# A change to a kernel

A Trainium2 kernel in raw Bass. Each change is traced through the code before it is run; then its result is given, and at the end why.

## The inputs

The reference program's inputs, by name, type and shape:

~~~text
x: float32 [8, 256, 512]
ctx_2048: float32 [8, 256, 512]
mask_BxSxS2_ff0: float32 [8, 256, 256]
g_xattn: float32 [1]
g_ffn: float32 [1]
L0_xattn_wq: float32 [512, 512]
L0_xattn_bq: float32 [512]
L0_xattn_wk: float32 [512, 512]
L0_xattn_bk: float32 [512]
L0_xattn_wv: float32 [512, 512]
L0_xattn_bv: float32 [512]
L0_xattn_wo: float32 [512, 512]
L0_xattn_bo: float32 [512]
L0_ffn_w_gate: float32 [1408, 512]
L0_ffn_w_up: float32 [1408, 512]
L0_ffn_w_down: float32 [512, 1408]
L0_ffn_up_reorder_index: int32 [512]
L0_ffn_down_reorder_index: int32 [1408]
~~~

## The kernel

This version passes the check below. Parts that the changes do not touch are left out, as marked.

~~~python
from collections import namedtuple
from contextlib import ExitStack
import concourse.bass as bass
from concourse import mybir
F32 = mybir.dt.float32
BF16 = mybir.dt.bfloat16
FP16 = mybir.dt.float16
ALU = mybir.AluOpType
ACT = mybir.ActivationFunctionType
AX = mybir.AxisListType
P = 128
ROUND = 1.5 * 2.0**23
# ... lines 13 to 15 left out
EPS_LN = 1e-5
SLOTS = 16
LEAD = 12
# ... lines 19 to 32 stand in the diff
        return
    eng.wait_ge(sem, count)
def need_alone(eng, passed, *waits):
# ... lines 36 to 39 left out
def build(nc, x, ctx_in, mask, g_xattn, g_ffn, wq, bq, wk, bk, wv, bv, wo, bo,
          w_gate, w_up, w_down, up_index, down_index, out):
    NB, N, C = x.shape
# ... lines 43 to 46 left out
    NT = N // P
# ... lines 48 to 53 left out
    CHUNKS = [(0, 512), (512, 512), (1024, I - 1024)]
    NCH = len(CHUNKS)
# ... lines 56 to 58 left out
    with ExitStack() as stack:
        def sb(name, shape, dt=F32):
            return stack.enter_context(nc.sbuf_tensor(name, shape, dt))
# ... lines 62 to 98 left out
        sx_row = sb("sx_row", [P, N])
# ... lines 100 to 111 left out
        probT = sb("probT", [P, 4, LC, N])
        oT = sb("oT", [P, HG, N])
        rows = sb("rows", [P, NT, C])
        os_ = sb("os", [P, 3, NT])
        x2 = sb("x2", [P, NT, C])
# ... lines 117 to 122 stand in the diff
        var2_last = sb("var2_last", [P, 2, NT])
        x2s_last = sb("x2s_last", [P, 6, NT])
        ts_last = sb("ts_last", [P, 5, NT])
        q8_last = sb("q8_last", [P, NT * I], BF16)
        x2T = sb("x2T", [P, CC, N], BF16)
        gate = sb("gate", [P, 2, 512])
        up = sb("up", [P, 2, 512])
# ... lines 130 to 146 left out
        wg_scale, wu_scale = wgu_scale[:, 0, :], wgu_scale[:, 1, :]
        bank = [stack.enter_context(nc.psum_tensor(f"bank_{n}", [P, 512], F32))
                for n in ("h0", "h1", "h2", "h3", "o", "a", "g", "u")]
        HEAD_BANK, O_BANK, A_BANK, G_BANK, U_BANK = bank[0:4], bank[4], bank[5], bank[6], bank[7]
# ... lines 151 to 166 left out
        consts_zero consts pow_const bias_ready tanh_ready w8_scaled w8_rounded w8_ints pro_turned pro_out
        wo_bc wo_scale_ready wf_scaled wf_mag wf_lifted wf_sum wf_ready wf_turned wf_out
        x_stats x_moments x_neg_mean x_var x_centred x_plus_ready x_scaled x_rounded x_ints xT_ready sx_ps
# ... lines 170 to 176 stand in the diff
        s_last = {n: sem(n + "_last") for n in names[names.index("oqT_ps"):names.index("stored")]}
        block = stack.enter_context(nc.Block())
        def k_bank(W, hf):
            return A_BANK if hf == 0 else O_BANK if W else G_BANK
# ... lines 181 to 188 left out
        ints8 = rows[:, :, :].rearrange("p t c -> p (t c)").bitcast(BF16)
# ... lines 190 to 229 left out
        def _(sp):
# ... lines 231 to 245 left out
            def blocks(b):
# ... lines 247 to 278 left out
                def t_turn(slot):
                    t, k = slot // NCH, slot % NCH
                    off, w = CHUNKS[k]
# ... lines 282 to 290 left out
            def steady_step_order(k):
                k.o_turn(0); k.o_turn(1); k.x_turn(0); k.x_turn(1); k.x2_turn(0); k.x2_turn(1); k.x_load(0); k.t_turn(0)
                k.t_turn(1); k.t_turn(2); k.ctx_load(0); k.t_turn(3); k.t_turn(4); k.t_turn(5); k.mask_load(0)
# ... lines 294 to 303 left out
        def _(pool):
# ... lines 305 to 331 left out
            def blocks(b, par, A, OLD, D, W):
# ... lines 333 to 336 left out
                def load(slot):
                    k = (b * SLOTS + slot) // 2 + 2
                    if 4 <= k < W_UNITS:
                        pool.wait_ge(s["wf_ready"], k - 3)
                        load_unit(k)
                def x_var(slot):
                    need_alone(pool, (s["pow_const"], 1), (s["x_moments"], b + 1))
                    pool.tensor_scalar(ve[:, :], mv[:, :, 1], EPS_LN, None, ALU.add).then_inc(s["x_var"], 1)
                    pool.wait_ge(s["x_var"], 2 * b + 1)
                    pool.tensor_tensor(rstd[:, :], ve[:, :], neg_half[:, :], ALU.pow).then_inc(s["x_var"], 1)
                def x2_add(slot):
                    need(pool, s["stored"], 16 * B2)
                    for t in range(NT):
                        pool.wait_ge(f["y_scaled"], 2 * B2 + t + 1)
                        pool.tensor_tensor(x2[:, t, :], rows[:, t, :], x_plus[:, par, t, :], ALU.add).then_inc(f["x2_ready"], 1)
                def x2_var(slot):
                    need_alone(pool, (s["pow_const"], 1), (f["x2_moments"], d - 1))
                    pool.tensor_scalar(ve2[:, :], mv2[:, :, 1], EPS_LN, None, ALU.add).then_inc(f["x2_var"], 1)
                    pool.wait_ge(f["x2_var"], 2 * B2 + 1)
                    pool.tensor_tensor(rstd2[:, :], ve2[:, :], neg_half[:, :], ALU.pow).then_inc(f["x2_var"], 1)
                def x_plus_bias(slot):
# ... lines 358 to 360 left out
                    need(pool, f["x2_ready"], 2 * (d - 1))
# ... lines 362 to 364 left out
                def up_scale(slot):
                    c = slot - 6
                    off, w = CHUNKS[c % NCH]
                    pool.wait_ge(f["u_ready"], 1 + 6 * B2 + c + 1)
                    pool.tensor_tensor(up[:, c % 2, 0:w], up[:, c % 2, 0:w], wu_scale[:, off:off + w], ALU.mult).then_inc(f["u_scaled"], 1)
# ... lines 370 to 379 stand in the diff
                    t = (slot - 13) // 2
                    pool.wait_ge(f["y2_ready"], 1 + 2 * B2 + t + 1)
                    pool.tensor_tensor(x2[:, t, :], x2[:, t, :], y2[:, :], ALU.add).then_inc(f["out_ready"], 1)
                def out_store(slot):
                    pool.wait_ge(f["out_ready"], 1 + 2 * (d - 1))
                    pool.dma_start(out[bass.ds(b - 2, 1)].rearrange("o (t p) c -> p (o t) c", p=P), x2[:, :, :]).then_inc(s["stored"], 16)
# ... lines 386 to 403 stand in the diff
                steady_step_order(blocks(b, b % 2, True, True, True, False))
            tail_order(blocks(NB, 0, False, True, True, False), blocks(NB + 1, 1, False, False, True, False))
        @block.scalar
        def _(act):
            act.dma_start(index[:, :], down_index.rearrange("(c p) -> p c", p=P), allow_slow_non_contiguous=True).then_inc(s["index_loaded"], 16)
            for name in ("tT_out_act", "u_ready"):
                act.sem_inc(s[name], 1)
                act.sem_inc(s_last[name], 1)
            def round8(name, n):
                act.wait_ge(s["w8_scaled"], 3 * (n + 1))
                for c in range(CC):
                    ins = act.activation(raw8[name][:, c, :], raw8[name][:, c, :], ACT.Identity, bias=ROUND, scale=w8_r[:, n, c:c + 1])
# ... lines 416 to 444 left out
            def blocks(b, par, A, NEW, OLD, D, W):
# ... lines 446 to 451 left out
                def mag_t(t, k):
                    act.wait_ge(f["t_scaled"], 8 * B2 + 4 * t + 4)
                    off, w = CHUNKS[k]
# ... lines 455 to 465 left out
                def k_out(hf):
                    act.wait_ge(s["k_ps"], 2 * b + hf + 1)
                    need(act, s["scored"], 16 * (b - 1))
                    for o in range(2):
                        ins = act.activation(kf[:, par, 2 * hf + o, :], k_bank(W, hf)[:, o * L:(o + 1) * L], ACT.Identity,
                                             bias=bk_col[:, 2 * hf + o:2 * hf + o + 1])
                    ins.then_inc(s["k_ready"], 1)
                def pro_round_q(slot):
                    round8("q", 0)
                def unit_mag_0(slot):
                    mag_unit(0)
                def gate_tanhs(slot):
                    act.wait_ge(s["small_loaded"], 64)
                    act.activation(tgate[:, :], gates[:, :], ACT.Tanh).then_inc(s["tanh_ready"], 1)
                    act.wait_ge(s["tanh_ready"], 1)
                    act.activation(tgate_half[:, :], tgate[:, 1:2], ACT.Copy, scale=0.5).then_inc(s["tanh_ready"], 1)
                    act.wait_ge(s["tanh_ready"], 2)
                def pro_round_o(slot):
                    round8("o", 1)
                def wo_scaled(slot):
                    act.wait_ge(s["wo_bc"], 1)
                    act.activation(wo_scale[:, :], O_BANK[:, :], ACT.Copy, scale=tgate[:, 0:1]).then_inc(s["wo_scale_ready"], 1)
                def oqT_high(slot):
                    act.wait_ge(f["oqT_ps"], d - 1)
                    if not OLD:
                        act.wait_ge(s["q_ps"], 2 * NB)
                    act.wait_ge(f["d_ps"], 1 + 2 * B2)
                    act.activation(turned[:, 2 * N:4 * N], U_BANK[:, :], ACT.Identity, bias=-ROUND).then_inc(f["oq_out_act"], 1)
                def k_out_1(slot):
                    k_out(1)
                def x_int(slot):
                    for t in range(NT):
                        act.wait_ge(s["x_rounded"], 2 * b + t + 1)
                        act.activation(x_ints(b)[:, t, :], centred(b)[:, t, :], ACT.Identity, bias=-ROUND).then_inc(s["x_ints"], 1)
                def o_int(slot):
                    for t in range(NT):
                        act.wait_ge(s["o_rounded"], 2 * (b - 2) + t + 1)
                        act.activation(ints_o[:, t, :], rows[:, t, :], ACT.Identity, bias=-ROUND).then_inc(s["o_ints"], 1)
                def tT_high(slot):
# ... lines 505 to 510 left out
                    act.activation(turned[:, 8 * P:IC * P], half(U_BANK)[:, 0:(IC - 8) * P], ACT.Copy).then_inc(f["tT_out_act"], 1)
                def up_copy(slot):
                    c = slot - 6
                    t, w = c // NCH, CHUNKS[c % NCH][1]
                    act.wait_ge(f["u_ps"], 1 + 6 * B2 + c + 1)
                    act.wait_ge(f["t_ready"], 1 + 6 * B2 + max(c - 1, 0))
                    act.activation(up[:, c % 2, 0:w], U_BANK[:, 0:w], ACT.Copy, scale=x2s[:, 5, t:t + 1]).then_inc(f["u_ready"], 1)
                def t_mag_0(slot):
                    mag_t((slot - 10) // 2, 0)
                def t_mag_1(slot):
                    mag_t((slot - 10) // 2, 1)
                def t_mag_2(slot):
                    mag_t((slot - 11) // 2, 2)
                def head_exp(slot):
# ... lines 525 to 531 left out
                    for t in range(NT):
                        ins = act.activation(prob_of[slot4][:, t, :], prob_of[slot4][:, t, :], ACT.Exp,
                                             bias=neg_max[:, slot4, t:t + 1], scale=-1.0,
                                             accum_out=row_sum[:, hb, t * H + h:t * H + h + 1])
                    ins.then_inc(s["exped"], 1)
                def head_probT(slot):
                    n = 16 * b + slot - LEAD
                    act.wait_ge(s["turned_ps"], n)
                    need(act, s["pv_done"], 4 * b + (slot - 17) // 4 + 1)
                    act.activation(probT[:, (slot + 3) % 4, :, :].rearrange("p a b -> p (a b)"),
                                   HEAD_BANK[(slot + 3) % 4][:, :], ACT.Copy).then_inc(s["turned_out"], 1)
                def group_oT(slot):
                    g = slot // 4
                    act.wait_ge(s["pv_done"], 4 * (b - 1) + g + 1)
                    need(act, s["o_ps"], 2 * (b - 1))
                    act.activation(oT[:, g, :], O_BANK[:, 0:N], ACT.Copy).then_inc(s["oT_ready"], 1)
                def o_round(slot):
                    act.wait_ge(s["o_scaled"], 4 * b)
                    for t in range(NT):
                        act.activation(rows[:, t, :], rows[:, t, :], ACT.Identity, bias=ROUND,
                                       scale=os_[:, 2, t:t + 1]).then_inc(s["o_rounded"], 1)
                def k_out_0(slot):
                    k_out(0)
                def x_centre(slot):
                    act.wait_ge(s["x_neg_mean"], b + 1)
                    for t in range(NT):
                        ins = act.activation(centred(b)[:, t, :], x_in[:, t, :], ACT.Identity, bias=neg_mean[:, t:t + 1])
                    ins.then_inc(s["x_centred"], 1)
                def x_round(slot):
                    act.wait_ge(s["x_scaled"], 5 * b + 5)
# ... lines 562 to 567 stand in the diff
                    mag_x2(1)
                def q_high(slot):
                    hf = slot - 7
                    act.wait_ge(s["q_scaled"], 2 * b + hf + 1)
                    for o in range(2):
                        ins = act.activation(qf[:, par, 2 * hf + o, :], qf[:, par, 2 * hf + o, :], ACT.Identity,
                                             bias=bq_col[:, 2 * hf + o:2 * hf + o + 1])
                    ins.then_inc(s["q_ready"], 1)
                def gate_tanh(slot):
                    c = slot - 6
                    w = CHUNKS[c % NCH][1]
                    act.wait_ge(f["g_ready"], 1 + 6 * B2 + c + 1)
                    act.wait_ge(f["t_ready"], 1 + 6 * B2 + c)
                    act.activation(th[:, 0:w], gate[:, c % 2, 0:w], ACT.Tanh, scale=0.5).then_inc(f["tanh_done"], 1)
                def unit_copy(slot):
                    for k in W and copied_unit(SLOTS * b + slot) or []:
                        copy_unit(k)
                def unit_mag(slot):
                    for k in W and lifted_unit(SLOTS * b + slot) or []:
                        mag_unit(k)
# ... lines 588 to 636 stand in the diff
                steady_step_order(blocks(b, b % 2, True, True, True, True, False))
            tail_order(blocks(NB, 0, False, False, True, True, False), blocks(NB + 1, 1, False, False, False, True, False))
        @block.tensor
        def _(pe):
            for name in ("d_ps", "tT_ps", "u_ps"):
# ... lines 642 to 912 left out
            def steady_step_order(k):
# ... lines 914 to 942 left out
        def _(dve):
# ... lines 944 to 1003 left out
            def blocks(b, par, A, NEW, OLD, D, W):
# ... lines 1005 to 1027 left out
                def t_chunk(c):
# ... lines 1029 to 1033 left out
                    dve.scalar_tensor_tensor(t_sb[t][:, off:off + w], th[:, 0:w], 1.0, up[:, c % 2, 0:w], ALU.add,
                                             ALU.mult).then_inc(f["t_ready"], 1)
# ... lines 1036 to 1054 left out
                def pro_o(slot):
                    pro_evac("o")
                def x_stats(slot):
# ... lines 1058 to 1060 left out
                    ins.then_inc(s["x_stats"], 1)
# ... lines 1062 to 1066 left out
                    dve.tensor_scalar(neg_mean[:, :], mv[:, :, 0], -1.0, None, ALU.mult).then_inc(s["x_neg_mean"], 1)
                def oqT_low(slot):
                    dve.wait_ge(f["oqT_ps"], d - 1)
# ... lines 1070 to 1072 left out
                    dve.tensor_scalar(turned[:, 0:2 * N], G_BANK[:, :], ROUND, None, ALU.subtract).then_inc(f["oq_out_dve"], 1)
                def head_mask(slot):
# ... lines 1075 to 1085 left out
                def x2T_copy(slot):
                    n = 16 * b + slot - LEAD
                    dve.wait_ge(f["x2T_ps"], d - 1)
                    if not OLD:
# ... lines 1090 to 1098 stand in the diff
                    if t == 0:
                        dve.wait_ge(s["q_ps"], at_most(2 * (b + 1), 2 * NB))
                    else:
                        dve.wait_ge(f["d_ps"], 1 + 2 * B2 + 1)
                    dve.tensor_copy(turned[:, 0:8 * P], half(G_BANK)).then_inc(f["tT_out_dve"], 1)
                def v_evac(slot):
                    v_out(slot - 11)
                def o_norm(slot):
# ... lines 1107 to 1111 left out
                    dve.wait_ge(s["o_ps"], 2 * (b - 1) + t + 1)
                    dve.tensor_tensor(rows[:, t, :].rearrange("p (h d) -> p h d", h=H),
                                      (A_BANK, U_BANK if A and not W else O_BANK)[t][:, :].rearrange("p (h d) -> p h d", h=H),
                                      rinv[:, t * H:(t + 1) * H].unsqueeze(2).to_broadcast([P, H, Dh]), ALU.mult).then_inc(s["o_normed"], 1)
                def o_max(slot):
                    t = slot - 14
                    dve.wait_ge(s["o_normed"], 2 * (b - 1) + t + 1)
                    dve.tensor_reduce(os_[:, 0, t:t + 1], rows[:, t, :], AX.X, ALU.max, apply_absolute_value=True).then_inc(s["o_scaled"], 1)
                def o_scales(slot):
                    dve.wait_ge(s["o_scaled"], 4 * b - 2)
                    dve.tensor_scalar(os_[:, 1, :], os_[:, 0, :], 1.0 / 127.0, EPS_Q, ALU.mult, ALU.max).then_inc(s["o_scaled"], 1)
                    dve.wait_ge(s["o_scaled"], 4 * b - 1)
                    dve.reciprocal(os_[:, 2, :], os_[:, 1, :]).then_inc(s["o_scaled"], 1)
                def gate_scale(slot):
                    c = slot - 6
                    t, (off, w) = c // NCH, CHUNKS[c % NCH]
                    dve.wait_ge(f["g_ps"], 6 * B2 + c + 1)
# ... lines 1129 to 1138 stand in the diff
                def unit_scale(slot):
                    for k in W and scaled_unit(SLOTS * b + slot) or []:
                        scale_unit(k)
                def q_scale_1(slot):
                    q_scale(1)
                def t_mul(slot):
                    t_chunk(slot - 7)
                def y_scale(slot):
                    for t, bk_ in enumerate((U_BANK, G_BANK)):
                        dve.wait_ge(f["y_ps"], 2 * B2 + t + 1)
                        dve.scalar_tensor_tensor(rows[:, t, :], bk_[:, :], os_[:, 1, t:t + 1], wo_scale[:, :], ALU.mult,
                                                 ALU.mult).then_inc(f["y_scaled"], 1)
                    if not OLD:
                        dve.wait_ge(s["x_plus_ready"], NB)
                        dve.wait_ge(s["x_centred"], NB)
                        for t in range(NT):
                            dve.wait_ge(f["y_scaled"], 2 * B2 + t + 1)
                            dve.tensor_tensor(x2[:, t, :], rows[:, t, :], x_plus[:, par, t, :], ALU.add).then_inc(f["x2_ready"], 1)
                def x_scales(slot):
                    dve.wait_ge(s["x_centred"], b + 1)
                    dve.wait_ge(s["x_var"], 2 * b + 2)
                    dve.tensor_reduce(xs[:, 0, :], centred(b), AX.X, ALU.max, apply_absolute_value=True).then_inc(s["x_scaled"], 1)
                    dve.wait_ge(s["x_scaled"], 5 * b + 1)
                    dve.tensor_tensor(xs[:, 1, :], xs[:, 0, :], rstd[:, :], ALU.mult).then_inc(s["x_scaled"], 1)
                    dve.wait_ge(s["x_scaled"], 5 * b + 2)
                    dve.tensor_scalar(xs[:, 2, :], xs[:, 1, :], 1.0 / 127.0, EPS_Q, ALU.mult, ALU.max).then_inc(s["x_scaled"], 1)
                    dve.wait_ge(s["x_scaled"], 5 * b + 3)
                    need(dve, s["sx_ps"], b)
                    dve.reciprocal(xs[:, 3, :], xs[:, 2, :])
                    dve.tensor_scalar(xs[:, 1, :], xs[:, 2, :], ISD, None, ALU.mult).then_inc(s["x_scaled"], 1)
                    dve.wait_ge(s["x_scaled"], 5 * b + 4)
                    dve.tensor_tensor(xs[:, 4, :], xs[:, 3, :], rstd[:, :], ALU.mult).then_inc(s["x_scaled"], 1)
                def x2_stats(slot):
                    dve.wait_ge(f["x2_ready"], 2 * (d - 1))
                    for t in range(NT):
                        ins = dve.bn_stats(stats2[:, t, :], x2[:, t, :])
                    ins.then_inc(f["x2_stats"], 1)
                    need_alone(dve, (s["consts"], 3), (f["x2_stats"], d - 1))
# ... lines 1177 to 1187 stand in the diff
                    dve.wait_ge(f["x2_scaled"], 5 * B2 + 1)
                    dve.tensor_scalar(x2s[:, 1, :], x2s[:, 0, :], 1.0 / 448.0, None, ALU.mult).then_inc(f["x2_scaled"], 1)
                    dve.tensor_scalar(x2s[:, 2, :], x2s[:, 0, :], 1.0 / 448.0 / TWO20, None, ALU.mult).then_inc(f["x2_scaled"], 1)
                    dve.wait_ge(f["x2_scaled"], 5 * B2 + 3)
                    dve.reciprocal(x2s[:, 3:5, :], x2s[:, 1:3, :]).then_inc(f["x2_scaled"], 1)
                    dve.wait_ge(f["x2_var"], 2 * (d - 1))
                    dve.tensor_tensor(x2s[:, 5, :], x2s[:, 1, :], rstd2[:, :], ALU.mult).then_inc(f["x2_scaled"], 1)
                def bias_scale(slot):
                    dve.wait_ge(s["small_loaded"], 64)
                    dve.tensor_scalar(bq_col[:, :], bq_col[:, :], ISD, None, ALU.mult).then_inc(s["bias_ready"], 1)
                    dve.wait_ge(s["row_loaded"], 32)
                    dve.wait_ge(s["tanh_ready"], 1)
                    dve.tensor_scalar(bo_row[:, :], bo_row[:, :], tgate[:, 0:1], None, ALU.mult).then_inc(s["bias_ready"], 1)
                def x2_sum_0(slot):
                    sum_fp8(f, *x2_job(0))
                def x2_sub_0(slot):
                    sub_fp8(f, *x2_job(0))
                def x2_sum_1(slot):
                    sum_fp8(f, *x2_job(1))
                def x2_sub_1(slot):
                    sub_fp8(f, *x2_job(1))
                def t_sum_0(slot):
                    sum_fp8(f, *t_job((slot - 10) // 2, 0))
                def t_sum_1(slot):
                    sum_fp8(f, *t_job((slot - 10) // 2, 1))
                def t_sub_0(slot):
                    sub_fp8(f, *t_job((slot - 10) // 2, 0))
                def t_sub_1(slot):
                    sub_fp8(f, *t_job((slot - 10) // 2, 1))
                def t_sum_2(slot):
                    sum_fp8(f, *t_job((slot - 11) // 2, 2))
                def t_sub_2(slot):
                    sub_fp8(f, *t_job((slot - 11) // 2, 2))
                def t_mul_last(slot):
                    t_chunk(NT * NCH - 1)
                def q_scale_0(slot):
                    q_scale(0)
                def t_scales(slot):
# ... lines 1226 to 1230 left out
                    dve.tensor_scalar(ts_[:, 1, t:t + 1], ts_[:, 0, t:t + 1], 1.0 / 448.0, None, ALU.mult).then_inc(f["t_scaled"], 1)
                    dve.tensor_scalar(ts_[:, 2, t:t + 1], ts_[:, 0, t:t + 1], 1.0 / 448.0 / TWO20, None, ALU.mult).then_inc(f["t_scaled"], 1)
                    dve.wait_ge(f["t_scaled"], k0 + 3)
                    dve.reciprocal(ts_[:, 3:5, t:t + 1], ts_[:, 1:3, t:t + 1]).then_inc(f["t_scaled"], 1)
                def y2_scale(slot):
# ... lines 1236 to 1238 left out
                    if t == 0 and not OLD:
                        dve.wait_ge(s["out_ready"], 1 + 2 * (NB - 1))
                    dve.scalar_tensor_tensor(y2[:, :], G_BANK[:, :], ts_[:, 1, t:t + 1], wd_scale[:, :], ALU.mult,
                                             ALU.mult).then_inc(f["y2_ready"], 1)
                    if not OLD:
                        dve.wait_ge(f["y2_ready"], 1 + 2 * B2 + t + 1)
# ... lines 1245 to 1273 stand in the diff
                k.v_evac(11); k.head_mask(11); k.t_mul(11); k.t_sum_2(11); k.t_sub_1(10); k.t_mul_last(11)
                k.t_sub_2(11); k.t_scales(11); k.v_evac(12); k.head_mask(12); k.head_mask(13); k.head_mask(14)
                k.t_sum_0(12); k.t_sum_1(12); k.t_sub_0(12); k.head_mask(15); k.t_sub_1(12); k.t_sum_2(13)
                k.y2_scale(13); k.t_sub_2(13); k.o_norm(14); k.o_norm(15); k.o_max(14); k.o_max(15); k.o_scales(15)
# ... lines 1278 to 1289 stand in the diff
                e.t_mul(10); e.gate_scale(11); k.t_sub_0(12); e.t_scales(9); k.t_sum_1(12); k.t_sum_2(13); e.t_mul(11)
                k.t_sub_1(12); e.t_sum_0(10); e.t_mul_last(11); e.t_sub_0(10); e.t_sum_1(10); k.t_sub_2(13)
                k.y2_scale(13); e.t_sum_2(11); e.t_scales(11); e.t_sub_1(10); e.t_sub_2(11); e.t_sum_0(12)
                k.y2_scale(15); e.t_sub_0(12); e.tT_low(12); e.t_sum_1(12); e.t_sum_2(13); e.t_sub_1(12); e.t_sub_2(13)
                e.y2_scale(13); e.tT_low(14); e.y2_scale(15)
            first_step_order(blocks(0, 0, True, True, False, False, True))
            second_step_order(blocks(1, 1, True, True, True, False, True))
            for b in range(2, NB):
                steady_step_order(blocks(b, b % 2, True, True, True, True, False))
# ... lines 1299 to 1325 left out
~~~

## The check

Each version is built for the chip and then run in the instruction-level simulator with its race detector on. The run must end, and the outputs must be finite and agree with the reference within bounds. A version can fail by a data race, a semaphore race, a deadlock, NaN or inf, wrong values, a read of memory that it has not written, or a refusal by the build. The simulator fills memory that was never written with NaN and refuses most reads of bytes that still belong to an earlier tile. The race detector takes semaphore waits and drains, with what follows from them, as order. Queue order serves between TensorE's matmuls and transposes, except in the row-tile case below; on another engine it does not order a compute instruction's write after an earlier compute instruction's read, whatever the distance. It also counts as data races, when nothing orders them, two engines on one PSUM bank and 32-partition quadrant, reads included; two matmuls from different row tiles of one tiling mode into one bank and quadrant; and two Pool instructions in which different Q7 cores both read or both write the same 16 partitions, the cores being counted from each operand's start partition. A wait on an engine's compute instruction covers its earlier compute instructions. Most reads of SBUF or PSUM bytes last written under another tensor's name are refused, padding included.

## Change 1, to the kernel above

~~~diff
--- before.py
+++ after.py
@@ -19,14 +19,14 @@
 SpBlocks = namedtuple('SpBlocks', """x_load ctx_load mask_load x_turn o_turn x2_turn t_turn""")
 PoolBlocks = namedtuple('PoolBlocks', """load x_var x2_add x2_var x_plus_bias up_scale gate_up out_add out_store""")
 ActBlocks = namedtuple('ActBlocks', """pro_round_q unit_mag_0 gate_tanhs pro_round_o wo_scaled oqT_high k_out_1 x_int o_int tT_high up_copy t_mag_0 t_mag_1
-t_mag_2 head_exp head_probT group_oT o_round k_out_0 x_centre x_round x2_mag_0 x2_mag_1 q_high gate_tanh unit_copy
+t_mag_2 head_exp head_probT group_oT o_round k_out_0 x_centre x_round x2_centre sx_copy x2_mag_0 x2_mag_1 q_high gate_tanh unit_copy
 unit_mag""")
 PeBlocks = namedtuple('PeBlocks', """pro_turn_q pro_turn_o wo_scale_turn head_score head_turn oqT_turn group_pv x2T_turn o_turn sx_turn
 unit_turn k_project_even k_project_odd v_project_low v_project_high q_project_0 first_score y_project gate_project
 up_project q_project_1 tT_turn down_project_low down_project_high""")
 DveBlocks = namedtuple('DveBlocks', """unit_scale_0 pro_scale_q pro_int_q unit_round_0 pro_q pro_scale_o pro_int_o pro_o x_stats oqT_low head_mask
-x2T_copy sx_copy tT_low v_evac o_norm o_max o_scales gate_scale unit_round unit_scale q_scale_1 t_mul y_scale x_scales x2_stats
-x2_centre x2_max bias_scale x2_sum_0 x2_sub_0 x2_sum_1 x2_sub_1 t_sum_0 t_sum_1 t_sub_0 t_sub_1 t_sum_2 t_sub_2 t_mul_last
+x2T_copy tT_low v_evac o_norm o_max o_scales gate_scale unit_round unit_scale q_scale_1 t_mul y_scale x_scales x2_stats
+x2_max bias_scale x2_sum_0 x2_sub_0 x2_sum_1 x2_sub_1 t_sum_0 t_sum_1 t_sub_0 t_sub_1 t_sum_2 t_sub_2 t_mul_last
 q_scale_0 t_scales y2_scale""")
 def need(eng, sem, count):
     if isinstance(count, int) and count <= 0:
@@ -117,6 +117,7 @@
         stats2 = sb("stats2", [P, NT, 6])
         mv2 = sb("mv2", [P, NT, 2])
         var2 = sb("var2", [P, 2, NT])
+        neg_mean2 = sb("neg_mean2", [P, 2, NT])
         x2s = sb("x2s", [P, 6, NT])
         stats2_last = sb("stats2_last", [P, NT, 6])
         mv2_last = sb("mv2_last", [P, NT, 2])
@@ -170,7 +171,7 @@
         sx_ready k_ps k_ready q_ps q_scaled q_ready v_ps v_ready
         o_ints oqT_ready_0 oqT_ready_1 x2T_ready_0 x2T_ready_1 tT_low_0 tT_low_1 tT_high_0 tT_high_1
         scored masked exped turned_ps turned_out pv_done oT_ready sums_inv
-        o_ps o_normed o_scaled o_rounded oqT_ps oq_out_dve oq_out_act y_ps y_scaled x2_ready x2_stats x2_moments x2_var
+        o_ps o_normed o_scaled o_rounded oqT_ps oq_out_dve oq_out_act y_ps y_scaled x2_ready x2_stats x2_moments x2_neg_mean x2_var
         x2_centred x2_scaled mag_ready sum_ready q8_ready x2T_ps x2T_ready g_ps u_ps g_ready u_ready tanh_done
         u_scaled gu_ready t_ready t_scaled tT_ps tT_out_dve tT_out_act d_ps y2_ready out_ready stored""".split()
         s = {n: sem(n) for n in names}
@@ -370,10 +371,7 @@
                 def gate_up(slot):
                     c = slot - 6
                     w = CHUNKS[c % NCH][1]
-                    if OLD:
-                        pool.wait_ge(f["u_scaled"], 6 * B2 + c + 1)
-                    else:
-                        pool.wait_ge(f["u_ready"], 1 + 6 * B2 + c + 1)
+                    pool.wait_ge(f["u_scaled"], 6 * B2 + c + 1)
                     pool.wait_ge(f["g_ready"], 1 + 6 * B2 + c + 1)
                     pool.tensor_tensor(up[:, c % 2, 0:w], gate[:, c % 2, 0:w], up[:, c % 2, 0:w], ALU.mult).then_inc(f["gu_ready"], 1)
                 def out_add(slot):
@@ -386,18 +384,26 @@
                 return PoolBlocks(
                     load, x_var, x2_add, x2_var, x_plus_bias, up_scale, gate_up, out_add, out_store)
             def first_step_order(k):
-                k.load(6); k.x_var(0); k.load(4); k.load(8); k.load(10); k.x_plus_bias(4); k.load(14); k.load(12)
+                k.load(6); k.x_var(0); k.load(4); k.load(8)
+                k.load(10); k.x_plus_bias(4); k.load(14); k.load(12)
             def second_step_order(k):
-                k.load(2); k.x_plus_bias(4); k.load(0); k.load(4); k.x_var(0); k.load(8); k.load(6)
+                k.load(2); k.x_plus_bias(4); k.load(0); k.load(4)
+                k.x_var(0); k.load(8); k.load(6)
             def steady_step_order(k):
-                k.x_var(0); k.x2_add(1); k.x_plus_bias(4); k.x2_var(2); k.up_scale(6); k.gate_up(6); k.up_scale(7)
-                k.gate_up(7); k.up_scale(8); k.gate_up(8); k.up_scale(9); k.gate_up(9); k.up_scale(10); k.up_scale(11)
-                k.gate_up(10); k.gate_up(11); k.out_add(13); k.out_add(15); k.out_store(16)
+                k.x_var(0); k.x2_add(1); k.x_plus_bias(4); k.x2_var(2)
+                k.up_scale(6); k.gate_up(6); k.up_scale(7); k.gate_up(7)
+                k.up_scale(8); k.gate_up(8); k.up_scale(9); k.gate_up(9)
+                k.up_scale(10); k.up_scale(11); k.gate_up(10); k.gate_up(11)
+                k.out_add(13); k.out_add(15); k.out_store(16)
             def tail_order(k, e):
-                k.x2_add(1); k.x2_var(2); k.up_scale(6); k.gate_up(6); k.up_scale(7); k.gate_up(7); k.up_scale(8)
-                k.gate_up(8); k.up_scale(9); k.gate_up(9); k.up_scale(10); k.gate_up(10); k.up_scale(11); k.gate_up(11)
-                e.x2_var(2); e.gate_up(6); e.gate_up(7); e.gate_up(8); e.gate_up(9); e.gate_up(10); e.gate_up(11)
-                k.out_add(13); k.out_add(15); k.out_store(16); e.out_store(16)
+                k.x2_add(1); k.x2_var(2); k.up_scale(6); k.gate_up(6)
+                k.up_scale(7); k.gate_up(7); k.up_scale(8); k.gate_up(8)
+                k.up_scale(9); k.gate_up(9); k.up_scale(10); k.gate_up(10)
+                k.up_scale(11); k.gate_up(11); e.x2_var(2); e.up_scale(6)
+                e.gate_up(6); e.up_scale(7); e.gate_up(7); e.up_scale(8)
+                e.gate_up(8); e.up_scale(9); e.gate_up(9); e.up_scale(10)
+                e.gate_up(10); e.up_scale(11); e.gate_up(11); k.out_add(13)
+                k.out_add(15); k.out_store(16); e.out_store(16)
             first_step_order(blocks(0, 0, True, False, False, True))
             second_step_order(blocks(1, 1, True, True, False, True))
             for b in range(2, NB):
@@ -562,6 +568,15 @@
                     for t in range(NT):
                         act.activation(centred(b)[:, t, :], centred(b)[:, t, :], ACT.Identity,
                                        bias=ROUND, scale=xs[:, 4, t:t + 1]).then_inc(s["x_rounded"], 1)
+                def x2_centre(slot):
+                    act.wait_ge(f["x2_neg_mean"], d - 1)
+                    for t in range(NT):
+                        ins = act.activation(rows[:, t, :], x2[:, t, :], ACT.Identity,
+                                             bias=neg_mean2[:, 0 if f is s else 1, t:t + 1])
+                    ins.then_inc(f["x2_centred"], 1)
+                def sx_copy(slot):
+                    act.wait_ge(s["sx_ps"], b + 1)
+                    act.activation(sx_row[:, :], O_BANK[:, N:2 * N], ACT.Copy).then_inc(s["sx_ready"], 1)
                 def x2_mag_0(slot):
                     mag_x2(0)
                 def x2_mag_1(slot):
@@ -588,49 +603,71 @@
                 return ActBlocks(
                     pro_round_q, unit_mag_0, gate_tanhs, pro_round_o, wo_scaled, oqT_high, k_out_1,
                     x_int, o_int, tT_high, up_copy, t_mag_0, t_mag_1, t_mag_2, head_exp, head_probT, group_oT,
-                    o_round, k_out_0, x_centre, x_round, x2_mag_0, x2_mag_1, q_high, gate_tanh, unit_copy, unit_mag)
+                    o_round, k_out_0, x_centre, x_round, x2_centre, sx_copy, x2_mag_0, x2_mag_1, q_high, gate_tanh, unit_copy, unit_mag)
             def first_step_order(k):
-                k.unit_mag_0(0); k.unit_mag(2); k.gate_tanhs(2); k.unit_copy(3); k.unit_copy(5); k.unit_mag(4)
-                k.pro_round_q(0); k.unit_mag(6); k.x_centre(0); k.pro_round_o(3); k.unit_copy(7); k.x_round(2)
-                k.x_int(2); k.k_out_0(3); k.k_out_1(4); k.wo_scaled(6); k.unit_mag(8); k.unit_mag(10); k.unit_copy(9)
-                k.q_high(7); k.q_high(8); k.unit_mag(12); k.unit_copy(11); k.head_exp(12); k.head_exp(13)
-                k.head_exp(15); k.head_exp(14); k.unit_copy(13); k.head_probT(14); k.unit_mag(14); k.head_probT(13)
+                k.unit_mag_0(0); k.unit_mag(2); k.gate_tanhs(2); k.unit_copy(3)
+                k.unit_copy(5); k.unit_mag(4); k.pro_round_q(0); k.unit_mag(6)
+                k.x_centre(0); k.pro_round_o(3); k.unit_copy(7); k.x_round(2)
+                k.x_int(2); k.k_out_0(3); k.k_out_1(4); k.wo_scaled(6)
+                k.unit_mag(8); k.unit_mag(10); k.unit_copy(9); k.sx_copy(7)
+                k.q_high(7); k.q_high(8); k.unit_mag(12); k.unit_copy(11)
+                k.head_exp(12); k.head_exp(13); k.head_exp(15); k.head_exp(14)
+                k.unit_copy(13); k.head_probT(14); k.unit_mag(14); k.head_probT(13)
                 k.head_probT(15); k.unit_copy(15)
             def second_step_order(k):
-                k.head_probT(0); k.unit_mag(0); k.head_exp(0); k.head_exp(1); k.group_oT(1); k.head_probT(1)
-                k.head_exp(2); k.head_probT(2); k.head_exp(3); k.unit_copy(1); k.x_centre(0); k.head_probT(3)
-                k.head_probT(4); k.unit_mag(2); k.unit_mag(4); k.unit_copy(3); k.x_round(2); k.x_int(2); k.k_out_0(3)
-                k.k_out_1(4); k.head_exp(4); k.head_exp(5); k.group_oT(5); k.unit_mag(6); k.head_exp(6); k.head_exp(7)
-                k.unit_copy(5); k.head_probT(5); k.head_probT(6); k.unit_copy(7); k.head_probT(7); k.head_probT(8)
-                k.unit_mag(8); k.head_exp(8); k.group_oT(9); k.head_exp(9); k.unit_mag(10); k.head_exp(10)
-                k.head_exp(11); k.head_probT(9); k.unit_copy(9); k.head_probT(10); k.q_high(7); k.head_probT(11)
-                k.q_high(8); k.head_probT(12); k.unit_copy(11); k.unit_mag(12); k.head_exp(12); k.head_exp(13)
-                k.head_exp(14); k.group_oT(13); k.unit_copy(13); k.head_probT(13); k.head_exp(15); k.unit_copy(15)
+                k.head_probT(0); k.unit_mag(0); k.head_exp(0); k.head_exp(1)
+                k.group_oT(1); k.head_probT(1); k.head_exp(2); k.head_probT(2)
+                k.head_exp(3); k.unit_copy(1); k.x_centre(0); k.head_probT(3)
+                k.head_probT(4); k.unit_mag(2); k.unit_mag(4); k.unit_copy(3)
+                k.x_round(2); k.x_int(2); k.k_out_0(3); k.k_out_1(4)
+                k.head_exp(4); k.head_exp(5); k.group_oT(5); k.unit_mag(6)
+                k.head_exp(6); k.head_exp(7); k.unit_copy(5); k.head_probT(5)
+                k.head_probT(6); k.unit_copy(7); k.head_probT(7); k.head_probT(8)
+                k.unit_mag(8); k.head_exp(8); k.group_oT(9); k.head_exp(9)
+                k.unit_mag(10); k.head_exp(10); k.head_exp(11); k.head_probT(9)
+                k.unit_copy(9); k.head_probT(10); k.sx_copy(7); k.q_high(7)
+                k.head_probT(11); k.q_high(8); k.head_probT(12); k.unit_copy(11)
+                k.unit_mag(12); k.head_exp(12); k.head_exp(13); k.head_exp(14)
+                k.group_oT(13); k.unit_copy(13); k.head_probT(13); k.head_exp(15)
+                k.unit_copy(15); k.head_probT(14); k.head_probT(15); k.o_round(15)
+            def steady_step_order(k):
+                k.head_probT(0); k.o_int(0); k.x_centre(0); k.head_exp(0)
+                k.head_exp(1); k.k_out_0(3); k.x_round(2); k.x_int(2)
+                k.head_exp(2); k.head_exp(3); k.head_probT(1); k.head_probT(2)
+                k.head_probT(3); k.head_probT(4); k.group_oT(1); k.x2_centre(3)
+                k.x2_mag_0(3); k.group_oT(5); k.x2_mag_1(3); k.head_exp(4)
+                k.head_exp(5); k.k_out_1(4); k.head_exp(6); k.sx_copy(7)
+                k.up_copy(6); k.head_exp(7); k.head_probT(5); k.up_copy(7)
+                k.gate_tanh(6); k.head_probT(6); k.head_probT(7); k.head_probT(8)
+                k.up_copy(8); k.gate_tanh(7); k.q_high(8); k.q_high(7)
+                k.gate_tanh(8); k.up_copy(9); k.head_exp(8); k.gate_tanh(9)
+                k.up_copy(10); k.t_mag_0(10); k.t_mag_1(10); k.up_copy(11)
+                k.head_exp(9); k.group_oT(9); k.gate_tanh(10); k.t_mag_2(11)
+                k.head_exp(10); k.head_exp(11); k.gate_tanh(11); k.head_probT(9)
+                k.head_probT(10); k.head_probT(12); k.head_probT(11); k.t_mag_0(12)
+                k.t_mag_1(12); k.head_exp(12); k.t_mag_2(13); k.group_oT(13)
+                k.head_exp(13); k.head_exp(14); k.head_exp(15); k.head_probT(13)
                 k.head_probT(14); k.head_probT(15); k.o_round(15)
-            def steady_step_order(k):
-                k.head_probT(0); k.o_int(0); k.x_centre(0); k.head_exp(0); k.head_exp(1); k.k_out_0(3); k.x_round(2)
-                k.x_int(2); k.head_exp(2); k.head_exp(3); k.head_probT(1); k.head_probT(2); k.head_probT(3)
-                k.head_probT(4); k.group_oT(1); k.x2_mag_0(3); k.group_oT(5); k.x2_mag_1(3); k.head_exp(4)
-                k.head_exp(5); k.k_out_1(4); k.head_exp(6); k.up_copy(6); k.head_exp(7); k.head_probT(5); k.up_copy(7)
-                k.gate_tanh(6); k.head_probT(6); k.head_probT(7); k.head_probT(8); k.up_copy(8); k.gate_tanh(7)
-                k.q_high(8); k.q_high(7); k.gate_tanh(8); k.up_copy(9); k.head_exp(8); k.gate_tanh(9); k.up_copy(10)
-                k.t_mag_0(10); k.t_mag_1(10); k.up_copy(11); k.head_exp(9); k.group_oT(9); k.gate_tanh(10)
-                k.t_mag_2(11); k.head_exp(10); k.head_exp(11); k.gate_tanh(11); k.head_probT(9); k.head_probT(10)
-                k.head_probT(12); k.head_probT(11); k.t_mag_0(12); k.t_mag_1(12); k.head_exp(12); k.t_mag_2(13)
-                k.group_oT(13); k.head_exp(13); k.head_exp(14); k.head_exp(15); k.head_probT(13); k.head_probT(14)
-                k.head_probT(15); k.o_round(15)
             def tail_order(k, e):
-                k.head_probT(0); k.o_int(0); k.head_exp(0); k.head_exp(1); k.head_exp(2); k.head_probT(1)
-                k.head_probT(2); k.head_exp(3); k.head_probT(3); k.group_oT(1); k.head_probT(4); k.group_oT(5)
-                k.x2_mag_0(3); k.head_exp(4); k.head_exp(5); k.head_exp(6); k.head_exp(7); k.x2_mag_1(3)
-                k.head_probT(5); k.head_probT(6); k.up_copy(6); k.head_probT(7); k.head_probT(8); k.gate_tanh(6)
-                k.up_copy(7); k.head_exp(8); k.head_exp(9); k.up_copy(8); k.group_oT(9); k.gate_tanh(7); k.head_exp(10)
-                k.head_exp(11); k.head_probT(9); k.head_probT(10); k.gate_tanh(8); k.head_probT(11); k.head_probT(12)
-                k.gate_tanh(9); k.group_oT(13); k.up_copy(9); k.t_mag_0(10); k.t_mag_1(10); k.up_copy(10); k.o_round(15)
-                e.oqT_high(0); k.t_mag_2(11); k.up_copy(11); e.x2_mag_0(3); e.x2_mag_1(3); k.gate_tanh(10)
-                k.gate_tanh(11); k.t_mag_0(12); e.gate_tanh(6); e.gate_tanh(7); e.gate_tanh(8); e.gate_tanh(9)
-                e.gate_tanh(10); k.t_mag_1(12); k.t_mag_2(13); e.t_mag_0(10); e.gate_tanh(11); e.t_mag_1(10)
-                e.t_mag_2(11); e.t_mag_0(12); e.t_mag_1(12); e.t_mag_2(13); e.tT_high(12); e.tT_high(14)
+                k.head_probT(0); k.o_int(0); k.head_exp(0); k.head_exp(1)
+                k.head_exp(2); k.head_probT(1); k.head_probT(2); k.head_exp(3)
+                k.head_probT(3); k.group_oT(1); k.head_probT(4); k.group_oT(5)
+                k.x2_centre(3); k.x2_mag_0(3); k.head_exp(4); k.head_exp(5)
+                k.head_exp(6); k.head_exp(7); k.x2_mag_1(3); k.head_probT(5)
+                k.head_probT(6); k.up_copy(6); k.head_probT(7); k.head_probT(8)
+                k.gate_tanh(6); k.up_copy(7); k.head_exp(8); k.head_exp(9)
+                k.up_copy(8); k.group_oT(9); k.gate_tanh(7); k.head_exp(10)
+                k.head_exp(11); k.head_probT(9); k.head_probT(10); k.gate_tanh(8)
+                k.head_probT(11); k.head_probT(12); k.gate_tanh(9); k.group_oT(13)
+                k.up_copy(9); k.t_mag_0(10); k.t_mag_1(10); k.up_copy(10)
+                k.o_round(15); e.oqT_high(0); k.t_mag_2(11); k.up_copy(11)
+                e.x2_centre(3); e.x2_mag_0(3); e.x2_mag_1(3); k.gate_tanh(10)
+                k.gate_tanh(11); k.t_mag_0(12); e.up_copy(6); e.gate_tanh(6)
+                e.up_copy(7); e.gate_tanh(7); e.up_copy(8); e.gate_tanh(8)
+                e.up_copy(9); e.gate_tanh(9); e.up_copy(10); e.gate_tanh(10)
+                k.t_mag_1(12); k.t_mag_2(13); e.t_mag_0(10); e.up_copy(11)
+                e.gate_tanh(11); e.t_mag_1(10); e.t_mag_2(11); e.t_mag_0(12)
+                e.t_mag_1(12); e.t_mag_2(13); e.tT_high(12); e.tT_high(14)
             first_step_order(blocks(0, 0, True, True, False, False, True))
             second_step_order(blocks(1, 1, True, True, True, False, True))
             for b in range(2, NB):
@@ -1090,9 +1127,6 @@
                         dve.wait_ge(s["v_ps"], 2 * NB)
                     dve.wait_ge(f["u_ps"], 1 + 6 * B2)
                     dve.tensor_copy(x2T[:, :, :].rearrange("p c n -> p (c n)"), half(U_BANK)).then_inc(f["x2T_ready"], 1)
-                def sx_copy(slot):
-                    dve.wait_ge(s["sx_ps"], b + 1)
-                    dve.tensor_copy(sx_row[:, :], O_BANK[:, N:2 * N]).then_inc(s["sx_ready"], 1)
                 def tT_low(slot):
                     t = (slot - 12) // 2
                     dve.wait_ge(f["tT_ps"], 1 + 2 * B2 + t + 1)
@@ -1129,10 +1163,6 @@
                     dve.wait_ge(f["t_ready"], 1 + 6 * B2 + max(c - 1, 0))
                     dve.scalar_tensor_tensor(gate[:, c % 2, 0:w], G_BANK[:, 0:w], x2s[:, 5, t:t + 1], wg_scale[:, off:off + w],
                                              ALU.mult, ALU.mult).then_inc(f["g_ready"], 1)
-                    if not OLD:
-                        dve.wait_ge(f["u_ps"], 1 + 6 * B2 + c + 1)
-                        dve.scalar_tensor_tensor(up[:, c % 2, 0:w], U_BANK[:, 0:w], x2s[:, 5, t:t + 1], wu_scale[:, off:off + w],
-                                                 ALU.mult, ALU.mult).then_inc(f["u_ready"], 1)
                 def unit_round(slot):
                     for k in W and rounded_unit(SLOTS * b + slot) or []:
                         round_unit(k)
@@ -1177,11 +1207,8 @@
                     for t in range(NT):
                         ins = dve.bn_aggr(mv2[:, t, :], stats2[:, t, :])
                     ins.then_inc(f["x2_moments"], 1)
-                def x2_centre(slot):
                     dve.wait_ge(f["x2_moments"], d - 1)
-                    for t in range(NT):
-                        ins = dve.tensor_scalar(rows[:, t, :], x2[:, t, :], mv2[:, t, 0:1], None, ALU.subtract)
-                    ins.then_inc(f["x2_centred"], 1)
+                    dve.tensor_scalar(neg_mean2[:, 0 if f is s else 1, :], mv2[:, :, 0], -1.0, None, ALU.mult).then_inc(f["x2_neg_mean"], 1)
                 def x2_max(slot):
                     dve.wait_ge(f["x2_centred"], d - 1)
                     dve.tensor_reduce(x2s[:, 0, :], rows[:, :, :], AX.X, ALU.max, apply_absolute_value=True).then_inc(f["x2_scaled"], 1)
@@ -1245,29 +1272,28 @@
                         dve.tensor_tensor(x2[:, t, :], x2[:, t, :], y2[:, :], ALU.add).then_inc(f["out_ready"], 1)
                 return DveBlocks(
                     unit_scale_0, pro_scale_q, pro_int_q, unit_round_0, pro_q, pro_scale_o, pro_int_o,
-                    pro_o, x_stats, oqT_low, head_mask, x2T_copy, sx_copy, tT_low, v_evac, o_norm, o_max,
-                    o_scales, gate_scale, unit_round, unit_scale, q_scale_1, t_mul, y_scale, x_scales, x2_stats,
-                    x2_centre, x2_max, bias_scale, x2_sum_0, x2_sub_0, x2_sum_1, x2_sub_1, t_sum_0, t_sum_1, t_sub_0,
+                    pro_o, x_stats, oqT_low, head_mask, x2T_copy, tT_low, v_evac, o_norm, o_max,
+                    o_scales, gate_scale, unit_round, unit_scale, q_scale_1, t_mul, y_scale, x_scales, x2_stats, x2_max, bias_scale, x2_sum_0, x2_sub_0, x2_sum_1, x2_sub_1, t_sum_0, t_sum_1, t_sub_0,
                     t_sub_1, t_sum_2, t_sub_2, t_mul_last, q_scale_0, t_scales, y2_scale)
             def first_step_order(k):
                 k.unit_scale_0(0); k.unit_scale(0); k.unit_round_0(0); k.unit_round(3); k.pro_scale_q(0)
                 k.unit_scale(2); k.x_stats(0); k.unit_scale(4); k.unit_round(5); k.pro_int_q(0); k.pro_scale_o(2)
                 k.unit_scale(6); k.x_scales(2); k.unit_round(7); k.pro_int_o(4); k.pro_q(0); k.pro_o(5); k.bias_scale(3)
-                k.unit_scale(8); k.sx_copy(7); k.q_scale_0(7); k.unit_scale(10); k.q_scale_1(8); k.unit_round(9)
+                k.unit_scale(8); k.q_scale_0(7); k.unit_scale(10); k.q_scale_1(8); k.unit_round(9)
                 k.unit_round(11); k.head_mask(12); k.head_mask(13); k.head_mask(14); k.head_mask(15); k.unit_round(13)
                 k.v_evac(11); k.unit_scale(12); k.unit_scale(14); k.unit_round(15); k.v_evac(12)
             def second_step_order(k):
                 k.head_mask(0); k.head_mask(1); k.head_mask(2); k.head_mask(3); k.x_stats(0); k.unit_round(1)
                 k.unit_scale(0); k.unit_scale(2); k.unit_scale(4); k.x_scales(2); k.head_mask(4); k.head_mask(5)
                 k.head_mask(6); k.head_mask(7); k.unit_round(3); k.unit_round(5); k.unit_scale(6); k.unit_round(7)
-                k.sx_copy(7); k.q_scale_0(7); k.head_mask(8); k.head_mask(9); k.unit_scale(8); k.q_scale_1(8)
+                k.q_scale_0(7); k.head_mask(8); k.head_mask(9); k.unit_scale(8); k.q_scale_1(8)
                 k.head_mask(10); k.head_mask(11); k.unit_round(9); k.unit_scale(10); k.unit_round(11); k.head_mask(12)
                 k.head_mask(13); k.head_mask(14); k.v_evac(11); k.v_evac(12); k.unit_round(13); k.head_mask(15)
                 k.o_norm(14); k.o_max(14); k.o_norm(15); k.o_max(15); k.o_scales(15)
             def steady_step_order(k):
                 k.x_stats(0); k.head_mask(0); k.head_mask(1); k.x_scales(2); k.y_scale(1); k.head_mask(2)
-                k.head_mask(3); k.x2_stats(2); k.x2_centre(3); k.x2_max(3); k.head_mask(4); k.x2_sum_0(4); k.x2_sub_0(4)
-                k.head_mask(5); k.head_mask(6); k.head_mask(7); k.x2_sum_1(4); k.x2_sub_1(4); k.sx_copy(7)
+                k.head_mask(3); k.x2_stats(2); k.x2_max(3); k.head_mask(4); k.x2_sum_0(4); k.x2_sub_0(4)
+                k.head_mask(5); k.head_mask(6); k.head_mask(7); k.x2_sum_1(4); k.x2_sub_1(4)
                 k.q_scale_0(7); k.gate_scale(6); k.gate_scale(7); k.q_scale_1(8); k.t_mul(7); k.gate_scale(8)
                 k.head_mask(8); k.t_mul(8); k.gate_scale(9); k.t_mul(9); k.t_scales(9); k.head_mask(9); k.gate_scale(10)
                 k.t_mul(10); k.t_sum_0(10); k.t_sub_0(10); k.head_mask(10); k.t_sum_1(10); k.gate_scale(11)
@@ -1278,12 +1304,12 @@
                 k.y2_scale(15)
             def tail_order(k, e):
                 k.head_mask(0); k.head_mask(1); k.head_mask(2); k.head_mask(3); k.y_scale(1); k.x2_stats(2)
-                k.x2_centre(3); k.x2_max(3); k.head_mask(4); k.head_mask(5); k.head_mask(6); k.x2_sum_0(4)
+                k.x2_max(3); k.head_mask(4); k.head_mask(5); k.head_mask(6); k.x2_sum_0(4)
                 k.x2_sub_0(4); k.head_mask(7); k.x2_sum_1(4); k.gate_scale(6); k.x2_sub_1(4); k.head_mask(8)
                 k.head_mask(9); k.gate_scale(7); k.t_mul(7); k.head_mask(10); k.head_mask(11); k.t_mul(8)
                 k.gate_scale(8); k.gate_scale(9); k.t_mul(9); k.t_scales(9); k.o_norm(14); k.o_norm(15); k.o_max(15)
                 k.o_max(14); k.o_scales(15); k.gate_scale(10); k.t_mul(10); k.gate_scale(11); e.oqT_low(0)
-                k.t_sum_0(10); k.t_sub_0(10); e.y_scale(1); e.x2_stats(2); e.x2_centre(3); e.x2_max(3); k.t_sum_1(10)
+                k.t_sum_0(10); k.t_sub_0(10); e.y_scale(1); e.x2_stats(2); e.x2_max(3); k.t_sum_1(10)
                 k.t_sum_2(11); e.x2_sum_0(4); e.x2_sub_0(4); e.x2_sum_1(4); e.x2_sub_1(4); k.t_mul(11); k.t_sub_1(10)
                 e.x2T_copy(5); k.t_mul_last(11); k.t_sub_2(11); k.t_scales(11); e.gate_scale(6); k.t_sum_0(12)
                 e.gate_scale(7); e.t_mul(7); e.gate_scale(8); e.t_mul(8); e.gate_scale(9); e.t_mul(9); e.gate_scale(10)
~~~

### Trace

1. The diff, in order.
 - Tuples: `x2_centre` and `sx_copy` move from `DveBlocks` to `ActBlocks`.
 - New SBUF `neg_mean2` [P, 2, NT] and new semaphore `x2_neg_mean`, inside the range copied to `s_last`.
 - Pool `gate_up` always waits on `u_scaled`; `e.up_scale(6..11)` join the Pool tail.
 - ACT gains `x2_centre` (reads `x2`, `neg_mean2`; writes `rows`) and `sx_copy` (`O_BANK[:, N:2N]` to `sx_row`). Both enter the step orders, and `e.up_copy(6..11)` join the tail.
 - DVE loses `sx_copy`, `x2_centre` and the `not OLD` write of `up`. `x2_stats` now also writes `neg_mean2`.

2. `neg_mean2`: DVE waits `x2_moments >= d - 1`, writes `neg_mean2[:, i, :]` from `mv2[:, :, 0]` (both [P, NT]) and increments `x2_neg_mean`. ACT waits on the same `d - 1`. The slot index splits `s` from `s_last`. Every byte ACT reads is written first, and a [P, 1] SBUF bias is legal. Growth is a few bytes per partition.

3. `rows`: does the ACT write meet an older reader? `x2_stats` waits `x2_ready >= 2*(d-1)`, which follows the Pool (or DVE) add that read `rows`, and ACT waits behind that through `x2_neg_mean`. DVE `x2_max` waits `x2_centred`, so later DVE uses are ordered. `out_add` rewrites `x2` only after `y2_ready`, a later DVE increment, so ACT's read of `x2` is also closed.

4. `x2` for block `e`: DVE `e.y_scale` writes `x2` while `k.out_add` is still pending, so `e` must use another buffer under that local name. Whether the ACT `blocks` binds the same one lies in left-out lines 446 to 451. This is not decided here.

5. `up` in the tail. `e.up_copy(6)` has c = 0 and writes its `up[:, 0]`; if that is the buffer of `k`, it was last read by `k.t_mul(11)` (chunk 4). It waits for the up projection, which needs `e.x2T_copy(5)`, issued on DVE after `k.t_mul(11)`. `e.up_copy(7)` writes its `up[:, 1]`, on the same condition last read by `k.t_mul_last(11)`. ACT's preceding `e.gate_tanh(6)` waits for `g_ready` from `e.gate_scale(6)`, which DVE issues after `k.t_mul_last(11)`. For c = 2 the wait is `t_ready >= 2`, chunk 0 done. Pool scales under `u_ready`, then `gate_up` waits `u_scaled >= c + 1`, incremented by the added `e.up_scale`. The product is unchanged: bank times `x2s` times `wu_scale`.

6. Tail progress: `e.x2_max(3)` on DVE now waits for ACT, whose `e.x2_centre(3)` follows `k.up_copy(11)`. That one needs `t_ready` for chunks 0 to 3, and chunk 3 is `k.t_mul(10)`, earlier on DVE than `e.x2_max(3)`. `k.t_mag_2(11)` also stands in front; its buffer wait is left out. No cycle shows in the printed waits.

7. `sx_copy`, data: ACT overwrites `sx_row` after its own earlier `q_high`, which waited `q_scaled >= 2*b + hf + 1` of the previous step, so the earlier scaling reads are done. The reader is DVE `q_scale`, whose body is left out. The old orders always put `sx_copy(7)` directly before `q_scale_0(7)`. `sx_row` holds the row form of the x scales, and `q_scaled` is the x-side product on which `q_high` adds the bias. A DVE read of a tile that ACT wrote has to be ordered after the write, here likely by a wait on `sx_ready`, and the Trainium skill's "VectorE: DVE Perf Modes" page says that even within DVE its DRAIN does not make a read-after-write safe. So `q_scale_0(7)` waits for the ACT `sx_copy(7)` of its step.

8. `sx_copy`, first step. ACT: `unit_mag(10); unit_copy(9); sx_copy(7)`. DVE: `unit_scale(8); q_scale_0(7); unit_scale(10)`. Does `unit_mag(10)` need `unit_scale(10)`? `unit_scale_0(0)` handles unit 0 and `unit_scale(0)` unit 1, and mags run 0, then slots 2, 4, and so on. So the mag at slot 10 is unit 5, scaled at slot 8, before `q_scale_0`. Rounds start at slot 3 with unit 1 and copies at slot 3 with unit 0, so copy slot 9 is unit 3, rounded at slot 7, also earlier. The heads start at 12, after `sx_copy`. No cycle between these two engines.

9. `sx_copy`, steady step. ACT: `head_exp(6); sx_copy(7)`. DVE: `head_mask(7)` precedes `q_scale_0(7)`. All exps before the copy (0 to 6) have their masks before `q_scale_0`. No cycle here.

10. `sx_copy`, second step (b = 1). ACT order: `unit_mag(8); head_exp(8); group_oT(9); head_exp(9); unit_mag(10); head_exp(10); head_exp(11); head_probT(9); unit_copy(9); head_probT(10); sx_copy(7); q_high(7)`.
 DVE order: `head_mask(7); unit_round(3); unit_round(5); unit_scale(6); unit_round(7); q_scale_0(7); head_mask(8); head_mask(9)`.
 Which mask does `head_exp(8)` need? In the first step masks and exps both run at 12 to 15, four of each, and `head_probT` with `n = 16 * b + slot - LEAD` gives n = 1 at slot 13. Head 0 is therefore masked and exponentiated at slot 12. The exp reads `neg_max[:, slot4, t]` and the masked scores, so exp at slot s needs mask at slot s. For b = 1, slot 8, it is head 12, the 13th mask. DVE has issued 4 + 8 = 12 masks before `q_scale_0(7)`.

11. Following that: ACT stops at `head_exp(8)` for the 13th mask. DVE issues it only after `q_scale_0(7)`. `q_scale_0(7)` waits for `sx_ready` = 2, whose second increment now belongs to ACT's `sx_copy(7)`, ten blocks behind `head_exp(8)`. Each waits on the other. Before the change DVE made the copy itself on `sx_ps` alone, so ACT's late `q_high(7)` held nothing up. A pending wait stops an in-order stream, so no timing opens the cycle.

12. Weighing: the cycle of step 11 is met at b = 1 on every schedule, before any tail code, so the unresolved `x2` binding of step 4 would come later. It rests on `q_scale` waiting for `sx_row`, whose lines are left out but whose role is fixed by the neighbouring blocks. The forecast is a deadlock.

Verdict before the run: it deadlocks (chance of passing: 6 in 100).

### Result

The version deadlocked.

~~~text
DeadlockException: Deadlock detected!
simulate(): machine quiescent with 55 timeline(s) still parked — deadlock:
  core 0 I-1140: parked on SemWait { wait: SyncWait { sync_type: semaphore, id: 165, ant_name: Some("masked"), wait_mode: sem_ge_imm, wait_value: Some(13), wait_reg: None }, receive_overhead_ns: 8 }
  core 0 I-3176: parked on SemWait { wait: SyncWait { sync_type: semaphore, id: 147, ant_name: Some("sx_ready"), wait_mode: sem_ge_imm, wait_value: Some(2), wait_reg: None }, receive_overhead_ns: 29 }
[cut]
~~~

## Trying a fix

Steps 10 and 11 found this fault: `I-1140`, parked on `masked` >= 13, is the wait of ACT's `head_exp(8)`, and `I-3176`, on `sx_ready` >= 2, waits for the same increment as DVE's `q_scale_0(7)`. The second step's `sx_copy(7)` must precede `head_exp(8)`.

~~~diff
--- before.py
+++ after.py
@@ -624,7 +624,7 @@
                 k.head_exp(6); k.head_exp(7); k.unit_copy(5); k.head_probT(5)
                 k.head_probT(6); k.unit_copy(7); k.head_probT(7); k.head_probT(8)
-                k.unit_mag(8); k.head_exp(8); k.group_oT(9); k.head_exp(9)
+                k.unit_mag(8); k.sx_copy(7); k.head_exp(8); k.group_oT(9); k.head_exp(9)
                 k.unit_mag(10); k.head_exp(10); k.head_exp(11); k.head_probT(9)
-                k.unit_copy(9); k.head_probT(10); k.sx_copy(7); k.q_high(7)
+                k.unit_copy(9); k.head_probT(10); k.q_high(7)
                 k.head_probT(11); k.q_high(8); k.head_probT(12); k.unit_copy(11)
                 k.unit_mag(12); k.head_exp(12); k.head_exp(13); k.head_exp(14)
~~~

ACT already reached `head_exp(8)`, so the copy's new place is reached. Before the change DVE copied ahead of `head_mask(8)`, so `sx_ps` cannot need `head_exp(8)` or anything behind it on ACT. Counts and contents stay, and the previous `q_high(8)` still covers the overwrite of `sx_row`. What the deadlock hid remains the risk: the steady order, the tail's left-out waits, and the unprinted binding of `x2` in ACT. A pass is likelier than not. Chance of passing: 76 in 100.

The patched version passed the check.

The run confirms the new place of `k.sx_copy(7)`: `b = 1` and the tail now finish with correct outputs in the simulator (the patched version was not run on a chip). It cures the fault; ACT keeps the copy, and no wait or count changed. It adds no wait on `sx_ps` to `head_exp(8)` and the blocks behind it: before change 1 the 13th mask, which `head_exp(8)` needs, already stood on DVE behind the copy. No other printed step order needed mending.

## Why change 1 failed

The deciding rule is that ACT and DVE each run their stream in order, so a parked wait holds everything behind it on that engine. The Trainium skill's PSUM page states strict FIFO queues for ScalarE and VectorE, and its page on debugging hangs names unsatisfiable semaphore waits as a cause. On a chip it would hang too; not run.

The trace in hindsight. Steps 10 and 11 decided it: 4 + 8 = 12 masks issued, against the 13th that the exp needs.

Step 11 is false in one count: "ten blocks behind `head_exp(8)`". `sx_copy(7)` is the ninth block after it.

Step 7 inferred the wait on `sx_ready` from left-out `q_scale` lines, and step 10 inferred the mask count without the left-out lines of `head_mask` and `head_exp`, their waits among them; the message bears out the mask count and shows that the second increment of `sx_ready` was missing, while the body of `q_scale`, its wait included, stays unseen. Step 8 numbered the units by a guess at left-out schedules.

The doubt in step 4 about ACT's `x2` binding, and the tail progress in step 6, are settled for the simulator by the patched version, which keeps those lines.

To carry over. When a block moves to another engine's in-order stream, find its consumer's place on the old engine and check, in each step order separately, that nothing ahead of the moved block waits, directly or through other engines, for an instruction behind that consumer. Here counting the semaphore increments issued before the consumer decided it.
